# A change to a kernel

A Trainium2 kernel in raw Bass. Each change is traced through the code before it is run; then its result is given, and at the end why.

## The inputs

From the reference program:

~~~python
kernel_name = 'mk_prb_d1_jaxref_r4_610d8c'
~~~

The reference program's inputs, by name, type and shape:

~~~text
L0_attn_x: float32 [1, 2048, 512]
L0_attn_Wq: float32 [512, 512]
L0_attn_Wkv: float32 [512, 256]
L0_attn_Wo: float32 [512, 512]
L0_attn_bo: float32 [512]
L0_ffn_gate_W_packed: int32 [4096, 256]
L0_ffn_gate_scales: float32 [4096, 16]
L0_ffn_up_W_packed: int32 [4096, 256]
L0_ffn_up_scales: float32 [4096, 16]
L0_ffn_down_W_packed: int32 [512, 2048]
L0_ffn_down_scales: float32 [512, 128]
~~~

## The kernel

This version passes the check below. Parts that the changes do not touch are left out, as marked.

~~~python
from contextlib import ExitStack
import numpy as np
import concourse.bass as bass
from concourse import mybir
F32 = mybir.dt.float32
F32R = mybir.dt.float32r
F16 = mybir.dt.float16
BF16 = mybir.dt.bfloat16
I32 = mybir.dt.int32
ALU = mybir.AluOpType
ACT = mybir.ActivationFunctionType
AX = mybir.AxisListType
RMAX = bass.bass_isa.ReduceOp.max
P = 128
T, C = 2048, 512
HEADS, KVH, HD = 16, 4, 32
REP = HEADS // KVH
MLP = 4096
BLOCK = 32
EPS = 1e-5
KT = C // P
CH = 512
NCH = T // CH
TPC = CH // P
NT = T // P
GROUP = 2 * P
NG = MLP // GROUP
WORDS = GROUP * C // 2 // P
SB = WORDS * 2 // BLOCK
assert NG == HEADS
AUG = 8
NB = 2
XS = 2.0 ** 4
WS = 2.0 ** 8
NIB = 2.0 ** 14
IS = 2.0 ** -10
LIM = 2.0 ** 60
GELU_C = 0.7978845608028654
GELU_A = 0.044715
SLOTS = 48
PV_LAG = 3
def score_blocks():
    out = []
    for c in range(NCH):
        d = TPC * c
        out += [(c, [(j, 0, 0)], CH) for j in range(d + 1)]
        out.append((c, [(d + 1, 0, P), (d + 3, 3 * P, 3 * P)], CH))
        out.append((c, [(d + 2, 0, 2 * P)], 2 * P))
    return out
BLOCKS = score_blocks()
NBLK = len(BLOCKS)
BLK_END = [sum(b[0] <= c for b in BLOCKS) for c in range(NCH)]
MAXP = [(c, i, m) for c in range(NCH) for i in range(TPC) for m in range(c + 1)]
NMAX = len(MAXP)
MAX_END = [sum(m[0] <= c for m in MAXP) for c in range(NCH)]
MAX_PER_SLOT = [2, 2, 2, 2, 2, 2] + [2, 1] * 4 + [2, 1] * 5 + [1]
MAX_AT = [list(range(sum(MAX_PER_SLOT[:s]), sum(MAX_PER_SLOT[:s + 1]))) for s in range(SLOTS)]
assert sum(MAX_PER_SLOT) == NMAX
TURN_MAX_AT = {3: 0, 7: 1, 14: 2, 25: 3}
SCORE_SLOTS = [s for s in range(6, SLOTS) if s - 1 not in TURN_MAX_AT][:NBLK]
SCORE_AT = {s: n for n, s in enumerate(SCORE_SLOTS)}
BLOCKS_BY_TURN = [sum(s <= turn for s in SCORE_SLOTS) for turn in TURN_MAX_AT]
VALUES_AT = {s + PV_LAG: n for s, n in SCORE_AT.items()}
assert max(VALUES_AT) < SLOTS
DECODE_FROM = {26: 0, 31: 1, 36: 2}
DECODE_AT = {s + i: (m, i) for s, m in DECODE_FROM.items() for i in range(5)}
TURN_W_AT = {31: (0, 0), 32: (0, 1), 36: (1, 0), 37: (1, 1), 41: (2, 0), 42: (2, 1)}
RECIP_AT = {20: 0, 21: 1, 22: 2, 23: 3}
ADD_PARTS_AT, NORMALISE_AT = 22, 25
def ffn_pieces():
    out = []
    for w in range(NCH):
        for a in range(2):
            out += [("gate", w, a, 0), ("gate", w, a, 1), ("up", w, a, 0), ("up", w, a, 1)]
            if w:
                out += [("down", w - 1, 2 * a, 0), ("down", w - 1, 2 * a + 1, 0)]
    return out + [("down", NCH - 1, t, 0) for t in range(TPC)]
PIECES = ffn_pieces()
assert len(PIECES) == SLOTS
def build(nc, x, Wq, Wkv, Wo, bo, packed, scales, augq, augk, out):
    x_d = x.rearrange("b t c -> (b t) c")
    out_d = out.rearrange("b t c -> (b t) c")
    q_s = nc.dram_tensor("q_parts", [2, HEADS * HD, T], F32, kind="Internal").ap()
    k_s = nc.dram_tensor("k_parts", [2, KVH * HD, T], F32, kind="Internal").ap()
    v_s = nc.dram_tensor("v_parts", [KVH, P, NT, 2 * HD], F32, kind="Internal").ap()
    aug_s = nc.dram_tensor("aug_rows", [HEADS * AUG, T], F32, kind="Internal").ap()
    o_s = nc.dram_tensor("o_heads", [HEADS + 1, HD, T], F32, kind="Internal").ap()
    with ExitStack() as ctx:
        def sb(name, shape, dt, c=ctx):
            return c.enter_context(nc.sbuf_tensor(name, shape, dt))
        def bank(name, c=ctx):
            return c.enter_context(nc.psum_tensor(name, [P, CH], F32))
        def sem(name):
            return ctx.enter_context(nc.semaphore(name))
# ... lines 95 to 108 left out
def preamble(nc, e):
# ... lines 110 to 113 left out
    with ExitStack() as ctx:
        def sb(name, shape, dt):
            return ctx.enter_context(nc.sbuf_tensor(name, shape, dt))
        def sem(name):
            return ctx.enter_context(nc.semaphore(name))
# ... lines 119 to 142 left out
        turn = [ctx.enter_context(nc.psum_tensor(f"turn{i}", [P, CH], F32)) for i in range(2)]
        proj = [ctx.enter_context(nc.psum_tensor(f"proj{i}", [P, CH], F32)) for i in range(2)]
        vps = ctx.enter_context(nc.psum_tensor("vps", [P, CH], F32))
# ... lines 146 to 172 left out
        NPROJ = KVH + 1
        with nc.Block() as block:
            @block.sync
            def _(sp):
                def load_x(c):
                    if c >= 2:
                        sp.wait_ge(turned, KT * (c - 1))
                    sp.dma_start(xin[c % 2][:], x_d[c * CH:(c + 1) * CH, :].rearrange("(j p) h -> p j h", p=P)
                                 ).then_inc(x_in[c % 2], 16)
# ... lines 182 to 193 left out
                for c in range(NCH):
                    cols = slice(c * CH, (c + 1) * CH)
                    if c + 2 < NCH:
                        load_x(c + 2)
                    for m in range(NPROJ):
# ... lines 199 to 201 left out
                        sp.wait_ge(part_lo, n + 1)
                        sp.dma_start(dst[0, rows, cols], ph[n % 2][:].bitcast(F32)).then_inc(q_out[n % 2], 16)
                        sp.dma_start(dst[1, rows, cols], pl[n % 2][:].bitcast(F32)).then_inc(q_out[n % 2], 16)
                    sp.wait_ge(v_lo, c + 1)
                    for g in range(KVH):
# ... lines 207 to 269 left out
            def _(act):
                def root(c):
                    act.wait_ge(var_done, c + 1)
                    nc.scalar.activation(sd[:], ve[:], ACT.Sqrt).then_inc(sqrt_done, 1)
                root(0)
                for c in range(NCH):
                    cols = slice(c * CH, (c + 1) * CH)
                    if c >= 2:
                        act.wait_ge(v_sum, c - 1)
                    for k in range(KT):
                        n = KT * c + k
                        act.wait_ge(turned, n + 1)
                        nc.scalar.activation(xt[c % 2][:, k, :], turn[n % 2][:], ACT.Copy).then_inc(xt_done, 1)
                        nc.scalar.activation(xh[:, k, cols], turn[n % 2][:], ACT.Copy, scale=XS).then_inc(xh_done, 1)
                    if c + 1 < NCH:
                        root(c + 1)
                    for m in range(NPROJ):
                        n = NPROJ * c + m
                        act.wait_ge(projected, n + 1)
                        if n >= 2:
                            act.wait_ge(q_out[n % 2], 32 * (n // 2))
                        nc.scalar.activation(ph[n % 2][:], proj[n % 2][:], ACT.Copy,
                                             scale=float(np.float32(1 / np.sqrt(np.float32(HD)))) if m < KVH else 1.0
                                             ).then_inc(part_hi, 1)
# ... lines 294 to 296 left out
                    nc.scalar.activation(vt[:, :, :, 0, :], vps[:].rearrange("p (j g d) -> p j g d", j=TPC, g=KVH),
                                         ACT.Copy).then_inc(v_hi, 1)
            @block.vector
            def _(dve):
                steps = [0]
                def link(ins):
                    steps[0] += 1
                    ins.then_inc(dve_step, 1)
                    dve.wait_ge(dve_step, steps[0])
# ... lines 306 to 328 left out
                def powers(src, dst, idst, step):
                    link(nc.vector.tensor_reduce(dst, src, AX.X, ALU.max))
                    link(nc.vector.tensor_reduce(idst, src, AX.X, ALU.min))
                    link(nc.vector.scalar_tensor_tensor(dst, idst, -1.0, dst, ALU.mult, ALU.max))
                    link(nc.vector.tensor_scalar(dst, dst, 1 / LIM, LIM, ALU.max, ALU.min))
                    link(nc.vector.tensor_scalar(dst.bitcast(I32), dst.bitcast(I32), 0x7F800000, None, ALU.bitwise_and))
                    link(nc.vector.tensor_scalar(idst.bitcast(I32), dst.bitcast(I32), -1.0, float(254 << 23),
                                                 ALU.mult, ALU.add))
# ... lines 337 to 370 left out
                for c in range(NCH):
                    cols = slice(c * CH, (c + 1) * CH)
                    for k in range(KT):
                        n = KT * c + k
                        dve.wait_ge(xh_done, n + 1)
                        nc.vector.scalar_tensor_tensor(xl[:, k, cols], turn[n % 2][:], XS, xh[:, k, cols],
                                                       ALU.mult, ALU.subtract).then_inc(xl_done, 1)
                    if c + 1 < NCH:
# ... lines 379 to 394 left out
def main_loop(nc, e):
# ... lines 396 to 399 left out
    with ExitStack() as ctx:
        def sb(name, shape, dt):
            return ctx.enter_context(nc.sbuf_tensor(name, shape, dt))
        def bank(name):
            return ctx.enter_context(nc.psum_tensor(name, [P, CH], F32))
        def sem(name):
            return ctx.enter_context(nc.semaphore(name))
        raw = [sb(f"raw{m}", [P, WORDS], I32) for m in range(3)]
        dec = sb("dec", [P, 2, WORDS], I32)
        wf = sb("wf", [P, 2 * WORDS], F32)
        wh = [sb(f"wh{b}", [P, 3, 2, C], F16) for b in range(2)]
        wl = [sb(f"wl{b}", [P, 3, 2, C], F16) for b in range(2)]
        cur = [sb(f"cur{b}", [P, 6], F32) for b in range(2)]
        gl = [sb(f"gl{a}", [P, CH], F32) for a in range(2)]
        prod = [sb(f"prod{a}", [P, CH], F32) for a in range(2)]
        ih = [sb(f"ih{b}", [P, 2, CH], F16) for b in range(2)]
        il = [sb(f"il{b}", [P, 2, CH], F16) for b in range(2)]
        qst = sb("qst", [P, NCH, CH], F32R)
        kst = [sb(f"kst{b}", [P, T], F32R) for b in range(2)]
        vst = [sb(f"vst{b}", [P, NT, 3 * HD], F32R) for b in range(2)]
        PR, PP = 3, 4
        p32 = [sb(f"p32_{i}", [P, CH], F32) for i in range(PR)]
        phi = [sb(f"phi{i}", [P, CH], F32R) for i in range(PP)]
        plo = [sb(f"plo{i}", [P, CH], F32R) for i in range(PP)]
        mxp = [sb(f"mxp{i}", [P, TPC, NCH], F32) for i in range(2)]
        mxc = sb("mxc", [P, TPC], F32)
        nmx = sb("nmx", [P, TPC, NB], F32)
        bhi = sb("bhi", [NB, CH], F32R)
        keep = sb("keep", [NB, 1], F32)
        oraw = [sb(f"oraw{i}", [3 * HD, CH], F32) for i in range(2)]
        o3 = [sb(f"o3_{b}", [P, 3, CH], F32) for b in range(2)]
        gate_ps, up_ps, turn_ps, max_ps, score_ps, o_ps = (
            bank(n) for n in ("gate_ps", "up_ps", "turn_ps", "max_ps", "score_ps", "o_ps"))
        down_ps = [bank(f"down_ps{i}") for i in range(2)]
        pair_ps = (max_ps, turn_ps)
        raw_in = [sem(f"raw_in{m}") for m in range(3)]
        kv_in = [sem(f"kv_in{b}") for b in range(2)]
        q_in = [sem(f"q_in{c}") for c in range(NCH)]
        const_in = sem("const_in")
        const_r = sem("const_r")
        keep_in = sem("keep_in")
        o_out = [sem(f"o_out{i}") for i in range(2)]
        on_out = sem("on_out")
        o3_ones = sem("o3_ones")
        recip_done = sem("recip_done")
        osum_done = sem("osum_done")
        on_done = sem("on_done")
        gate_done = sem("gate_done")
        up_done = sem("up_done")
        down_done = sem("down_done")
        max_done = sem("max_done")
        maxt_done = sem("maxt_done")
        score_done = sem("score_done")
        pv_done = sem("pv_done")
        wturn_done = sem("wturn_done")
        square_done = sem("square_done")
        inner_done = sem("inner_done")
        tanh_done = sem("tanh_done")
        gelu_done = sem("gelu_done")
        prod_done = sem("prod_done")
        ih_done = sem("ih_done")
        il_done = sem("il_done")
        exp_done = sem("exp_done")
        phi_done = sem("phi_done")
        plo_done = sem("plo_done")
        bhi_done = sem("bhi_done")
        brow_done = sem("brow_done")
        oraw_done = sem("oraw_done")
        red_done = sem("red_done")
        mxc_done = sem("mxc_done")
        nmx_done = sem("nmx_done")
        acc_done = sem("acc_done")
        cur_done = sem("cur_done")
        dec_step = sem("dec_step")
        wf_done = sem("wf_done")
        wh_done = sem("wh_done")
        wl_done = sem("wl_done")
        def loop(eng, body):
            with eng.Fori(0, HEADS // 2) as pair:
                for par in range(2):
                    body(pair * 2 + par, par, pair)
        SEEDED = (gelu_done, prod_done, acc_done, red_done, brow_done, exp_done, oraw_done, plo_done, il_done,
                  pv_done, down_done, mxc_done, maxt_done, square_done, on_done, on_out, *o_out)
        def after(signals):
            return signals + 1
        def since(base, k, ring):
            return base + max(k - ring + 1, 0)
        GU = 2 * NCH
        ND = NCH * TPC
        def decode_step(dve, m, step, g, before):
            if step == 0:
                dve.wait_ge(raw_in[m], (before + 1) * 16)
                nc.vector.tensor_scalar(dec[:, 0], raw[m][:], 28, 19, ALU.logical_shift_left,
                                        ALU.arith_shift_right).then_inc(dec_step, 1)
            if step == 1:
                nc.vector.tensor_scalar(dec[:, 1], raw[m][:], 24, 19, ALU.logical_shift_left,
                                        ALU.arith_shift_right).then_inc(dec_step, 1)
            if step == 2:
                dve.wait_ge(dec_step, before * 9 + m * 3 + 2)
                nc.vector.tensor_scalar(dec[:].rearrange("p a w -> p (a w)"), dec[:].rearrange("p a w -> p (a w)"),
                                        0x8E00, None, ALU.bitwise_and).then_inc(dec_step, 1)
            if step >= 3:
                b = step - 3
                if b == 0:
                    dve.wait_ge(dec_step, before * 9 + m * 3 + 3)
                    dve.wait_ge(wturn_done, before * 6 + 2 * m)
                codes = dec[:, b].bitcast(F16).rearrange("p (s j two) -> p s j two", j=BLOCK // 2, two=2)[:, :, :, 0]
                nc.vector.tensor_tensor(
                    wf[:].rearrange("p (s j two) -> p s j two", j=BLOCK // 2, two=2)[:, :, :, b], codes,
                    sc[m][:, bass.ds(g, 1), :].rearrange("p o s -> p (o s)").unsqueeze(2).broadcast_to([P, SB, BLOCK // 2]),
                    ALU.mult).then_inc(wf_done, 1)
        def turn_weights(pe, m, a, before, maxima):
            pe.wait_ge(wf_done, before * 6 + 2 * m + 2)
            if maxima is not None or 2 * m + a >= 2:
                pe.wait_ge(wl_done, before * 6 + 2 * m + a - 1)
            if maxima is not None:
                pe.wait_ge(red_done, after(maxima))
            for k in range(KT):
                at = a * C + k * P if m < 2 else k * GROUP + a * P
                mm = nc.tensor.transpose(pair_ps[a][:, k * P:(k + 1) * P], wf[:, at:at + P], ident[:])
            mm.then_inc(wturn_done, 1)
        def weights_hi(act, m, a, before, b):
            act.wait_ge(wturn_done, before * 6 + 2 * m + a + 1)
            if m == 2:
                act.wait_ge(cur_done, before + 1)
            nc.scalar.activation(wh[b][:, m, a, :], pair_ps[a][:], ACT.Copy,
                                 scale=1.0 if m < 2 else cur[b][:, 4 + a:5 + a]).then_inc(wh_done, 1)
        def weights_lo(dve, m, a, before, b):
            dve.wait_ge(wh_done, before * 6 + 2 * m + a + 1)
            nc.vector.scalar_tensor_tensor(wl[b][:, m, a, :], pair_ps[a][:], 1.0 if m < 2 else cur[b][:, 4 + a:5 + a],
                                           wh[b][:, m, a, :], ALU.mult, ALU.subtract).then_inc(wl_done, 1)
        with nc.Block() as block:
            @block.sync
            def _(sp):
                def load_raw(m, g):
                    if m < 2:
                        src = packed[m].rearrange("(g a p) w -> g p a w", a=2, p=P)[bass.ds(g, 1)]
                        dst = raw[m][:].rearrange("p (a w) -> p a w", a=2)
                    else:
                        src = packed[2].rearrange("(k p) (g w) -> g p k w", p=P, w=GROUP // 2)[bass.ds(g, 1)]
                        dst = raw[m][:].rearrange("p (k w) -> p k w", k=KT)
                    sp.dma_start(dst, src.rearrange("o p a w -> (o p) a w")).then_inc(raw_in[m], 16)
                def load_kv(i, b):
                    g = i // REP
                    for part, at in ((0, HD), (0, 2 * HD), (1, 3 * HD)):
                        sp.dma_start(kst[b][at:at + HD, :].bitcast(F32), k_s[part, bass.ds(g * HD, HD), :]).then_inc(kv_in[b], 16)
                    sp.dma_start(vst[b][:, :, 0:2 * HD].bitcast(F32), v_s[bass.ds(g, 1)].rearrange("o p t d -> (o p) t d")
                                 ).then_inc(kv_in[b], 16)
                def load_q(i, c):
                    cols = slice(c * CH, (c + 1) * CH)
                    sp.dma_start(qst[0:AUG, c, :].bitcast(F32), aug_s[bass.ds(i * AUG, AUG), cols]).then_inc(q_in[c], 16)
                    for part, at in ((0, HD), (1, 2 * HD), (0, 3 * HD)):
                        sp.dma_start(qst[at:at + HD, c, :].bitcast(F32), q_s[part, bass.ds(i * HD, HD), cols]).then_inc(q_in[c], 16)
                sp.dma_start(p32[0][0:AUG, :], augk[:, 0:CH]).then_inc(const_in, 16)
                for m in range(3):
                    load_raw(m, 0)
                for seeded in SEEDED:
                    sp.sem_inc(seeded, 1)
                for c in range(1, NCH):
                    sp.wait_ge(const_r, c)
                    sp.dma_start(p32[0][0:AUG, :], augk[:, c * CH:(c + 1) * CH]).then_inc(const_in, 16)
                sp.wait_ge(const_r, NCH + 3)
                load_kv(0, 0)
                for c in range(NCH):
                    load_q(0, c)
                for m in range(3):
                    sp.wait_ge(wf_done, 2 * m + 2)
                    load_raw(m, 1)
                def body(i, par, pair):
                    nxt = (i + 1) % HEADS
                    sp.wait_ge(pv_done, after(i * NBLK))
                    load_kv(nxt, 1 - par)
                    for c in range(NCH):
                        sp.wait_ge(score_done, i * NBLK + BLK_END[c])
                        load_q(nxt, c)
                        if c:
                            gather_o(i, c - 1, par)
                        if c == 2:
                            store_on(i)
                    for m in range(3):
                        sp.wait_ge(wf_done, (i + 1) * 6 + 2 * m + 2)
                        load_raw(m, (i + 2) % HEADS)
                    gather_o(i, NCH - 1, par)
                def gather_o(i, c, par):
                    sp.wait_ge(oraw_done, after(i * NCH + c + 1))
                    if c == 0:
                        sp.wait_ge(on_done, after(i))
                    for part in range(3):
                        sp.dma_start(o3[par][c * HD:(c + 1) * HD, part, :],
                                     oraw[c % 2][part * HD:(part + 1) * HD, :]).then_inc(o_out[c % 2], 16)
                def store_on(i):
                    sp.wait_ge(on_done, after(i + 1))
                    sp.dma_start(o_s[bass.ds(i, 1)].rearrange("o d (c t) -> (o c) d t", c=NCH), on[:]
                                 ).then_inc(on_out, 16)
# ... lines 594 to 603 left out
            def _(pe):
# ... lines 605 to 607 left out
                def body(i, par, pair):
                    def mlp(s, half):
                        kind, w, a, part = PIECES[s]
                        if kind == "down":
                            n = w * TPC + a
                            dst = down_ps[n % 2]
                            for q in range(3 * half, 3 * half + 3):
                                if q == 0:
                                    pe.wait_ge(ih_done, i * GU + 2 * w + 2)
                                    pe.wait_ge(acc_done, after(since(i * ND, n, 2)))
                                b, term = q // 3, q % 3
                                if term == 2:
# ... lines 620 to 638 left out
                    def maximum(n):
                        c, t, m = MAXP[n]
                        if t == 0 and m == 0:
                            pe.wait_ge(q_in[c], (i + 1) * 64)
                        pe.wait_ge(red_done, after(since(i * NMAX, n, 2)))
                        dst = pair_ps[n % 2]
                        diag = m == c
                        cols = (t + 1) * P if diag else CH
                        mm = nc.tensor.matmul(dst[:, 0:cols], qst[:, c, t * P:(t + 1) * P],
                                                 kst[par][:, m * CH:m * CH + cols], start=True, stop=True)
                        if diag:
                            mm = nc.tensor.matmul(dst[:, cols - P:cols], identb[:], mask_ts[:], start=False,
                                                     stop=True, skip_group_check=True)
                        mm.then_inc(max_done, 1)
                    def turn_max(c):
                        pe.wait_ge(nmx_done, i * NCH + c + 1)
                        pe.wait_ge(exp_done, after(i * NBLK + BLOCKS_BY_TURN[c]))
                        for t in range(TPC):
                            mm = nc.tensor.transpose(score_ps[0:NB, t * P:(t + 1) * P], nmx[:, t, :], ident[:])
                        mm.then_inc(maxt_done, 1)
                    def score(n):
                        c, tiles, _ = BLOCKS[n]
                        if n in BLOCKS_BY_TURN:
                            pe.wait_ge(brow_done, after(i * NCH + BLOCKS_BY_TURN.index(n) + 1))
                        pe.wait_ge(exp_done, after(i * NBLK + n))
                        for at, (j, col, tok) in enumerate(tiles):
                            width = CH - tok
                            diag = j >= TPC * c
                            mm = nc.tensor.matmul(score_ps[:, col:col + width], kst[par][:, j * P:(j + 1) * P],
                                                  qst[:, c, tok:CH], start=True, stop=True,
                                                  skip_group_check=True)
                            if diag:
                                mm = nc.tensor.matmul(score_ps[:, col:col + P], identb[:], mask_st[:], start=False,
                                                      stop=True, skip_group_check=True)
                        mm.then_inc(score_done, 1)
                    def values(n):
                        c, tiles, _ = BLOCKS[n]
                        if n == 0 or BLOCKS[n - 1][0] != c:
                            pe.wait_ge(oraw_done, after(i * NCH + c))
                        pe.wait_ge(phi_done, i * NBLK + n + 1)
                        pe.wait_ge(plo_done, after(i * NBLK + n + 1))
                        for src in (phi, plo):
                            for j, col, tok in tiles:
                                width = CH - tok
                                mm = nc.tensor.matmul(
                                    o_ps[0:3 * HD, tok:CH], vst[par][:, j, :], src[n % PP][:, col:col + width],
                                    start=(j == 0 and src is phi), stop=(n == BLK_END[c] - 1 and src is plo),
                                    skip_group_check=True)
                        mm.then_inc(pv_done, 1)
                    pe.wait_ge(kv_in[par], (pair + 1) * 64)
                    pe.wait_ge(wl_done, (i + 1) * 6)
                    for s in range(SLOTS):
                        if s in SCORE_AT:
                            score(SCORE_AT[s])
                        if MAX_AT[s]:
                            maximum(MAX_AT[s][0])
                        mlp(s, 0)
                        if s in VALUES_AT:
                            values(VALUES_AT[s])
                        if len(MAX_AT[s]) > 1:
                            maximum(MAX_AT[s][1])
                        mlp(s, 1)
                        if s in TURN_MAX_AT:
                            turn_max(TURN_MAX_AT[s])
                        if s in TURN_W_AT:
                            m, a = TURN_W_AT[s]
                            turn_weights(pe, m, a, i + 1, (i + 1) * NMAX)
                loop(pe, body)
            @block.scalar
            def _(act):
                for m in range(3):
                    for a in range(2):
                        weights_hi(act, m, a, 0, 0)
                def body(i, par, pair):
                    def square(n):
                        a = n % 2
                        act.wait_ge(gate_done, i * GU + n + 1)
                        act.wait_ge(prod_done, after(since(i * GU, n, 2)))
                        nc.scalar.activation(gl[a][:], gate_ps[:], ACT.Square,
                                             scale=cur[par][:, a:a + 1]).then_inc(square_done, 1)
                    def tanh(n):
                        a = n % 2
                        act.wait_ge(inner_done, i * GU + n + 1)
                        nc.scalar.activation(gl[a][:], gl[a][:], ACT.Tanh,
                                             scale=cur[par][:, 2 + a:3 + a]).then_inc(tanh_done, 1)
                    def exp(n):
                        cols = BLOCKS[n][2]
                        act.wait_ge(score_done, i * NBLK + n + 1)
                        act.wait_ge(plo_done, after(since(i * NBLK, n, PR)))
                        nc.scalar.activation(p32[n % PR][:, 0:cols], score_ps[:, 0:cols], ACT.Exp).then_inc(exp_done, 1)
                    def max_hi(c):
                        act.wait_ge(maxt_done, after(i * NCH + c + 1))
                        act.wait_ge(brow_done, after(i * NCH + c))
                        nc.scalar.activation(bhi[:], score_ps[0:NB, :], ACT.Copy).then_inc(bhi_done, 1)
                    def o_copy(c):
                        act.wait_ge(pv_done, after(i * NBLK + BLK_END[c]))
                        act.wait_ge(o_out[c % 2], after((i * 2 + c // 2) * 48))
                        nc.scalar.activation(oraw[c % 2][:], o_ps[0:3 * HD, :], ACT.Copy).then_inc(oraw_done, 1)
                    act.wait_ge(cur_done, i + 1)
                    for s in range(SLOTS + 2):
                        if s - 1 in TURN_MAX_AT:
                            max_hi(TURN_MAX_AT[s - 1])
                        if 1 <= s <= SLOTS and PIECES[s - 1][0] == "gate" and PIECES[s - 1][3]:
                            square(2 * PIECES[s - 1][1] + PIECES[s - 1][2])
                        if s in SCORE_AT:
                            exp(SCORE_AT[s])
                        if 2 <= s and PIECES[s - 2][0] == "gate" and PIECES[s - 2][3]:
                            tanh(2 * PIECES[s - 2][1] + PIECES[s - 2][2])
                        if s - 1 in TURN_W_AT:
                            m, a = TURN_W_AT[s - 1]
                            if (m, a) == (0, 0):
                                act.wait_ge(down_done, after(i * ND))
                            weights_hi(act, m, a, i + 1, 1 - par)
                        if VALUES_AT.get(s, -1) + 1 in BLK_END:
                            o_copy(BLOCKS[VALUES_AT[s]][0])
                loop(act, body)
            @block.vector
            def _(dve):
                for b in range(2):
                    nc.vector.memset(kst[b][0:HD, :].bitcast(F32), 0.0).then_inc(keep_in, 1)
                nc.vector.memset(qst[0:HD, :, :].bitcast(F32), 0.0).then_inc(keep_in, 1)
                dve.wait_ge(keep_in, 3)
                for c in range(NCH):
                    dve.wait_ge(const_in, 16 * (c + 1))
                    for b in range(2):
                        last = nc.vector.tensor_copy(kst[b][0:AUG, c * CH:(c + 1) * CH], p32[0][0:AUG, :])
                    last.then_inc(const_r, 1)
                nc.vector.memset(o3[1][:], 1.0).then_inc(o3_ones, 1)
                nc.vector.memset(vst[0][:, :, 2 * HD:].bitcast(F32), 1.0).then_inc(const_r, 1)
                nc.vector.memset(vst[1][:, :, 2 * HD:].bitcast(F32), 1.0).then_inc(const_r, 1)
                nc.vector.tensor_scalar(keep[:], ident[0:NB, 1:2], -1.0, None, ALU.mult).then_inc(const_r, 1)
                nc.vector.tensor_copy(cur[0][:], tab[:, 0, :]).then_inc(cur_done, 1)
                for m in range(3):
                    for step in range(5):
                        decode_step(dve, m, step, 0, 0)
                    for a in range(2):
                        weights_lo(dve, m, a, 0, 0)
                def reciprocals(i, q, b):
                    if q == 0:
                        for o in o_out:
                            dve.wait_ge(o, after(i * NCH // 2 * 48))
                    cols = slice(q * P, (q + 1) * P)
                    nc.vector.reciprocal(o3[b][:, 2, cols], o3[b][:, 2, cols]).then_inc(recip_done, 1)
                def body(i, par, pair):
                    nxt = (i + 1) % HEADS
                    def inner(n):
                        a = n % 2
                        dve.wait_ge(square_done, after(i * GU + n + 1))
                        nc.vector.scalar_tensor_tensor(gl[a][:], gl[a][:], 1.0, gate_ps[:], ALU.add, ALU.mult
                                                       ).then_inc(inner_done, 1)
                    def gelu(n):
                        a = n % 2
                        dve.wait_ge(tanh_done, i * GU + n + 1)
                        nc.vector.scalar_tensor_tensor(gl[a][:], gl[a][:], 1.0, gate_ps[:], ALU.add, ALU.mult
                                                       ).then_inc(gelu_done, 1)
                    def product(n):
                        a = n % 2
                        dve.wait_ge(up_done, i * GU + n + 1)
                        dve.wait_ge(gelu_done, after(i * GU + n + 1))
                        dve.wait_ge(il_done, after(since(i * GU, n, 2)))
                        nc.vector.scalar_tensor_tensor(prod[a][:], gl[a][:], 0.5 * IS / (XS * WS) ** 2, up_ps[:],
                                                       ALU.mult, ALU.mult).then_inc(prod_done, 1)
                    def product_hi(n):
                        w, a = n // 2, n % 2
                        dve.wait_ge(prod_done, after(i * GU + n + 1))
                        if a == 0:
                            dve.wait_ge(down_done, after(i * ND + max(TPC * (w - 1), 0)))
                        nc.vector.tensor_copy(ih[w % 2][:, a, :], prod[a][:]).then_inc(ih_done, 1)
                    def accumulate(n):
                        dve.wait_ge(down_done, after(i * ND + n + 1))
                        nc.vector.tensor_tensor(acc[:, n, :], down_ps[n % 2][:], acc[:, n, :], ALU.add
                                                ).then_inc(acc_done, 1)
                    def reduce(n):
                        c, t, m = MAXP[n]
                        cols = (t + 1) * P if m == c else CH
                        dve.wait_ge(max_done, i * NMAX + n + 1)
                        if t == 0 and m == 0:
                            dve.wait_ge(mxc_done, after(since(i * NCH, c, 2)))
                        nc.vector.tensor_reduce(mxp[c % 2][:, t, m:m + 1], pair_ps[n % 2][:, 0:cols], AX.X, ALU.max
                                                ).then_inc(red_done, 1)
                    def negate_max(c):
                        dve.wait_ge(red_done, after(i * NMAX + MAX_END[c]))
                        nc.vector.tensor_reduce(mxc[:], mxp[c % 2][:, :, 0:c + 1], AX.X, ALU.max).then_inc(mxc_done, 1)
                        dve.wait_ge(mxc_done, after(i * NCH + c + 1))
                        dve.wait_ge(maxt_done, after(i * NCH + c))
                        nc.vector.tensor_scalar(nmx[:], mxc[:].unsqueeze(2).broadcast_to([P, TPC, NB]), -1.0, None,
                                                ALU.mult).then_inc(nmx_done, 1)
                    def max_rows(c):
                        dve.wait_ge(bhi_done, i * NCH + c + 1)
                        nc.vector.scalar_tensor_tensor(qst[0:NB, c, :], bhi[:].bitcast(F32), keep[:, 0:1],
                                                       score_ps[0:NB, :], ALU.mult, ALU.add).then_inc(brow_done, 1)
                    def prob_hi(n):
                        cols = BLOCKS[n][2]
                        dve.wait_ge(exp_done, after(i * NBLK + n + 1))
                        dve.wait_ge(pv_done, after(since(i * NBLK, n, PP)))
                        nc.vector.tensor_copy(phi[n % PP][:, 0:cols], p32[n % PR][:, 0:cols]).then_inc(phi_done, 1)
                    dve.wait_ge(acc_done, after(i * ND))
                    for s in range(SLOTS + 2):
                        if s in RECIP_AT:
                            reciprocals(i, RECIP_AT[s], 1 - par)
                        last = PIECES[s - 1] if 1 <= s <= SLOTS else ("", 0, 0, 0)
                        n = 2 * last[1] + last[2]
                        if last[0] == "down":
                            accumulate(last[1] * TPC + last[2])
                        if s < SLOTS and MAX_AT[s]:
                            reduce(MAX_AT[s][0])
                        if last[0] == "up" and last[3]:
                            product(n)
                        if last[0] == "gate" and last[3]:
                            inner(n)
                        if s < SLOTS and MAX_AT[s] and MAX_AT[s][0] + 1 in MAX_END:
                            negate_max(MAXP[MAX_AT[s][0]][0])
                        if s in SCORE_AT:
                            prob_hi(SCORE_AT[s])
                        if last[0] == "up" and last[3]:
                            product_hi(n)
                        if s - 1 in TURN_MAX_AT:
                            max_rows(TURN_MAX_AT[s - 1])
                        if s < SLOTS and len(MAX_AT[s]) > 1:
                            reduce(MAX_AT[s][1])
                            if MAX_AT[s][1] + 1 in MAX_END:
                                negate_max(MAXP[MAX_AT[s][1]][0])
                        gate = PIECES[s - 2] if 2 <= s else ("", 0, 0, 0)
                        if gate[0] == "gate" and gate[3]:
                            gelu(2 * gate[1] + gate[2])
                        if s == DECODE_FIRST:
                            dve.wait_ge(gelu_done, after(i * GU))
                            dve.wait_ge(square_done, after(i * GU))
                            dve.wait_ge(wl_done, (i + 1) * 6)
                            nc.vector.tensor_copy(cur[1 - par][:], tab[:, bass.ds(nxt, 1), :].rearrange("p o c -> p (o c)")
                                                  ).then_inc(cur_done, 1)
                        if s in DECODE_AT:
                            decode_step(dve, *DECODE_AT[s], nxt, i + 1)
                        if s - 1 in TURN_W_AT:
                            weights_lo(dve, *TURN_W_AT[s - 1], i + 1, 1 - par)
                loop(dve, body)
                for q in range(4):
                    reciprocals(HEADS, q, 1)
            @block.gpsimd
            def _(pool):
                def add_parts(i, b):
                    for o in o_out:
                        pool.wait_ge(o, after(i * NCH // 2 * 48))
                    pool.wait_ge(on_out, after(16 * i))
                    nc.gpsimd.tensor_tensor(on[:], o3[b][:, 0, :], o3[b][:, 1, :], ALU.add).then_inc(osum_done, 1)
                def normalise(i, b):
                    pool.wait_ge(recip_done, 4 * (i + 1))
                    pool.wait_ge(osum_done, i + 1)
                    nc.gpsimd.tensor_tensor(on[:], on[:], o3[b][:, 2, :], ALU.mult).then_inc(on_done, 1)
                def body(i, par, pair):
                    def prob_lo(n):
                        cols = BLOCKS[n][2]
                        pool.wait_ge(phi_done, i * NBLK + n + 1)
                        pool.wait_ge(pv_done, after(since(i * NBLK, n, PP)))
                        nc.gpsimd.tensor_tensor(plo[n % PP][:, 0:cols], p32[n % PR][:, 0:cols],
                                                phi[n % PP][:, 0:cols].bitcast(F32), ALU.subtract).then_inc(plo_done, 1)
                    def product_lo(n):
                        w, a = n // 2, n % 2
                        pool.wait_ge(ih_done, i * GU + n + 1)
                        pool.wait_ge(down_done, after(i * ND + max(TPC * (w - 1), 0)))
                        nc.gpsimd.tensor_tensor(il[w % 2][:, a, :], prod[a][:], ih[w % 2][:, a, :], ALU.subtract
                                                ).then_inc(il_done, 1)
                    for s in range(SLOTS + 1):
                        if s == ADD_PARTS_AT:
                            if par == 0:
                                pool.wait_ge(o3_ones, 1)
                            add_parts(i, 1 - par)
                        if s == NORMALISE_AT:
                            normalise(i, 1 - par)
                        if 1 <= s and PIECES[s - 1][0] == "up" and PIECES[s - 1][3]:
                            product_lo(2 * PIECES[s - 1][1] + PIECES[s - 1][2])
                        if s in SCORE_AT:
                            prob_lo(SCORE_AT[s])
                loop(pool, body)
                add_parts(HEADS, 1)
                normalise(HEADS, 1)
DECODE_FIRST = min(DECODE_FROM)
def epilogue(nc, e):
    x_d, out_d, Wo, bo, o_s = (e[n] for n in ("x_d", "out_d", "Wo", "bo", "o_s"))
    acc, ident, oscale, on = (e[n] for n in ("acc", "ident", "oscale", "on"))
    with ExitStack() as ctx:
        def sb(name, shape, dt):
            return ctx.enter_context(nc.sbuf_tensor(name, shape, dt))
        def sem(name):
            return ctx.enter_context(nc.semaphore(name))
        wo = sb("wo", [P, KVH, C], F32)
        bias = sb("bias", [P, C], F32)
        ones = sb("ones", [P, P], F32)
        diag = sb("diag", [P, KT, P], F32)
        orow = sb("orow", [P, C], F32)
        oc = [sb(f"oc{c}", [P, KVH, CH], F32) for c in range(NCH)]
        xr = [sb(f"xr{c}", [P, TPC, C], F32) for c in range(NCH)]
        row_ps = ctx.enter_context(nc.psum_tensor("row_ps", [P, C], F32))
        YB = 6
        y_ps = [ctx.enter_context(nc.psum_tensor(f"y_ps{i}", [P, C], F32)) for i in range(YB)]
        wo_in = sem("wo_in")
        bias_in = sem("bias_in")
        o_in = [sem(f"o_in{c}") for c in range(NCH)]
        last_in = [sem(f"last_in{c}") for c in range(NCH)]
        x_in2 = [sem(f"x_in2{c}") for c in range(NCH)]
        diag_done = sem("diag_done")
        row_done = sem("row_done")
        orow_done = sem("orow_done")
        xb_done = sem("xb_done")
# ... lines 943 to 947 left out
        with nc.Block() as block:
            @block.sync
            def _(sp):
                def load_heads(c):
                    cols = slice(c * CH, (c + 1) * CH)
                    for g in range(KVH):
                        heads = REP if g < KVH - 1 else REP - 1
                        sp.dma_start(oc[c][0:heads * HD, g, :],
                                     o_s[1 + g * REP:1 + g * REP + heads, :, cols].rearrange("r d t -> (r d) t")
                                     ).then_inc(o_in[c], 16)
                    sp.dma_start(oc[c][(REP - 1) * HD:, KVH - 1, :], on[c * HD:(c + 1) * HD, :]).then_inc(last_in[c], 16)
                def load_x(c):
                    sp.dma_start(xr[c][:], x_d[c * CH:(c + 1) * CH, :].rearrange("(j p) h -> p j h", p=P)
                                 ).then_inc(x_in2[c], 16)
# ... lines 962 to 968 left out
            def _(act):
                for g in range(KVH):
                    for r in range(REP):
                        h = r * KVH + g
                        act.dma_start(wo[r * HD:(r + 1) * HD, g, :], Wo[h * HD:(h + 1) * HD, :]).then_inc(wo_in, 16)
                for n in range(NT):
                    act.wait_ge(y_read, n + 1)
                    act.dma_start(out_d[n * P:(n + 1) * P, :], xr[n // TPC][:, n % TPC, :]).then_inc(out_done, 16)
                act.wait_ge(out_done, 16 * NT)
            @block.tensor
            def _(pe):
                def project(n, g):
                    c, t = n // TPC, n % TPC
                    mm = nc.tensor.matmul(y_ps[n % YB][:], oc[c][:, g, t * P:(t + 1) * P], wo[:, g, :],
                                          start=(g == 0), stop=(g == KVH - 1))
                    if g == KVH - 1:
                        mm.then_inc(y_done, 1)
# ... lines 986 to 1006 left out
            def _(pool):
                pool.wait_ge(bias_in, 16)
                for c in range(NCH):
                    pool.wait_ge(x_in2[c], 16)
                    nc.gpsimd.tensor_tensor(xr[c][:], xr[c][:], bias[:].unsqueeze(1).broadcast_to([P, TPC, C]), ALU.add
                                            ).then_inc(xb_done, 1)
# ... lines 1013 to 1034 left out
def _round12(v):
    m, ex = np.frexp(np.asarray(v, np.float64))
    return np.ldexp(np.rint(m * 4096) / 4096, ex)
# ... lines 1038 to 1055 left out
_INS = ["L0_attn_x", "L0_attn_Wq", "L0_attn_Wkv", "L0_attn_Wo", "L0_attn_bo", "L0_ffn_gate_W_packed",
        "L0_ffn_gate_scales", "L0_ffn_up_W_packed", "L0_ffn_up_scales", "L0_ffn_down_W_packed", "L0_ffn_down_scales"]
def kernel(**inputs):
# ... lines 1059 to 1065 left out
    for name, a in given.items():
        arrays[f"in_{name}_dram"] = a
        ap[name] = nc.dram_tensor(f"in_{name}_dram", a.shape, mybir.dt.from_np(a.dtype), kind="ExternalInput").ap()
    out = nc.dram_tensor("out_0_dram", (1, T, C), F32, kind="ExternalOutput").ap()
# ... lines 1070 to 1075 left out
~~~

## The check

Each version is built for the chip and then run in the instruction-level simulator with its race detector on. The run must end, and the outputs must be finite and agree with the reference within bounds. A version can fail by a data race, a semaphore race, a deadlock, NaN or inf, wrong values, a read of memory that it has not written, or a refusal by the build. The simulator fills memory that was never written with NaN and refuses most reads of bytes that still belong to an earlier tile.

## Change 1, to the kernel above

~~~diff
--- before.py
+++ after.py
@@ -489,6 +489,8 @@
         def decode_step(dve, m, step, g, before):
             if step == 0:
                 dve.wait_ge(raw_in[m], (before + 1) * 16)
+                if m or not isinstance(before, int):
+                    dve.wait_ge(wf_done, before * 6 + 2 * m)
                 nc.vector.tensor_scalar(dec[:, 0], raw[m][:], 28, 19, ALU.logical_shift_left,
                                         ALU.arith_shift_right).then_inc(dec_step, 1)
             if step == 1:
@@ -726,6 +728,11 @@
                         act.wait_ge(score_done, i * NBLK + n + 1)
                         act.wait_ge(plo_done, after(since(i * NBLK, n, PR)))
                         nc.scalar.activation(p32[n % PR][:, 0:cols], score_ps[:, 0:cols], ACT.Exp).then_inc(exp_done, 1)
+                    def prob_hi(n):
+                        cols = BLOCKS[n][2]
+                        act.wait_ge(exp_done, after(i * NBLK + n + 1))
+                        act.wait_ge(pv_done, after(since(i * NBLK, n, PP)))
+                        nc.scalar.activation(phi[n % PP][:, 0:cols], p32[n % PR][:, 0:cols], ACT.Copy).then_inc(phi_done, 1)
                     def max_hi(c):
                         act.wait_ge(maxt_done, after(i * NCH + c + 1))
                         act.wait_ge(brow_done, after(i * NCH + c))
@@ -749,6 +756,8 @@
                             if (m, a) == (0, 0):
                                 act.wait_ge(down_done, after(i * ND))
                             weights_hi(act, m, a, i + 1, 1 - par)
+                        if s in SCORE_AT:
+                            prob_hi(SCORE_AT[s])
                         if VALUES_AT.get(s, -1) + 1 in BLK_END:
                             o_copy(BLOCKS[VALUES_AT[s]][0])
                 loop(act, body)
@@ -827,11 +836,6 @@
                         dve.wait_ge(bhi_done, i * NCH + c + 1)
                         nc.vector.scalar_tensor_tensor(qst[0:NB, c, :], bhi[:].bitcast(F32), keep[:, 0:1],
                                                        score_ps[0:NB, :], ALU.mult, ALU.add).then_inc(brow_done, 1)
-                    def prob_hi(n):
-                        cols = BLOCKS[n][2]
-                        dve.wait_ge(exp_done, after(i * NBLK + n + 1))
-                        dve.wait_ge(pv_done, after(since(i * NBLK, n, PP)))
-                        nc.vector.tensor_copy(phi[n % PP][:, 0:cols], p32[n % PR][:, 0:cols]).then_inc(phi_done, 1)
                     dve.wait_ge(acc_done, after(i * ND))
                     for s in range(SLOTS + 2):
                         if s in RECIP_AT:
@@ -842,18 +846,16 @@
                             accumulate(last[1] * TPC + last[2])
                         if s < SLOTS and MAX_AT[s]:
                             reduce(MAX_AT[s][0])
+                        if s - 1 in TURN_MAX_AT:
+                            max_rows(TURN_MAX_AT[s - 1])
                         if last[0] == "up" and last[3]:
                             product(n)
                         if last[0] == "gate" and last[3]:
                             inner(n)
                         if s < SLOTS and MAX_AT[s] and MAX_AT[s][0] + 1 in MAX_END:
                             negate_max(MAXP[MAX_AT[s][0]][0])
-                        if s in SCORE_AT:
-                            prob_hi(SCORE_AT[s])
                         if last[0] == "up" and last[3]:
                             product_hi(n)
-                        if s - 1 in TURN_MAX_AT:
-                            max_rows(TURN_MAX_AT[s - 1])
                         if s < SLOTS and len(MAX_AT[s]) > 1:
                             reduce(MAX_AT[s][1])
                             if MAX_AT[s][1] + 1 in MAX_END:
~~~

### Trace

1. Hunks in order.
- `decode_step`, step 0: adds `dve.wait_ge(wf_done, before * 6 + 2 * m)` before the write of `dec[:, 0]`.
- ACT body: new `prob_hi`, an `ACT.Copy` from `p32[n % 3]` to F32R `phi[n % 4]`; waits on `exp_done`, `pv_done`; increments `phi_done`.
- ACT slot loop: calls `prob_hi` after `weights_hi`, before `o_copy`.
- DVE body: `prob_hi` is removed, with its waits on `exp_done` and `pv_done`.
- DVE slot loop: `max_rows` moves ahead of `product`, `inner`, `negate_max` (`qst[0:NB]`, `bhi`, `score_ps`, `brow_done`).

2. Can the `wf_done` wait be met? Each matrix adds 2, in steps 3 and 4, on DVE itself. Prologue: m=0 skips it, m=1 needs 2, m=2 needs 4. Trip i=0: 6, 8, 10. Trip i=15: 96, 98, 100. All these increments precede the wait in DVE's stream, and `before` is a register expression in the loop, like the neighbouring waits.

3. Schedule. Blocks per chunk are 3, 7, 11, 15, so NBLK=36 and `BLK_END`=[3,10,21,36]. `SCORE_SLOTS` omits 8, 15, 26: blocks 0,1 at slots 6,7; 2..7 at 9..14; 8..17 at 16..25; 18..35 at 27..44. `values(n)` comes three slots later, the last at 47.

4. ACT `prob_hi(n)`, accesses. The read of `p32` follows `exp_done >= i*36+n+2`, which is `exp(n)` complete with the seed. The overwrite of `phi[n % 4]` waits for `values(n-4)`: n=4, i=0 needs 2, the seed plus `values(0)`. Pool's read of `phi` in `prob_lo(n-4)` precedes `plo_done`, which `values(n-4)` waits on. The overwrite of `p32` by `exp(n+3)` waits on `plo_done` for n, and that follows `phi_done` for n. `phi_done` keeps one producer and 36 increments per trip. SBUF to SBUF on ACT is legal, and an ACT Copy into an F32R tile is already printed: `bhi`.

5. Can ACT's new `pv_done` wait close a cycle? With block n at slot s, block n-4 scored at s-4 or earlier, so its `values` is at PE slot s-1 or earlier. PE's `values(n)` at s+3 needs `phi` from ACT's slot s. The `o_copy` stall after `prob_hi` needs PE's `values` of the same slot, whose `phi` came three slots before; the dependencies all point backwards.

6. What did the removed DVE waits order? `exp_done` for n implies `score_done` for n, so DVE learned PE's progress from them. The DVE writes with no PE wait of their own are the candidates. `negate_max`, `product_hi`, `accumulate` and `max_rows` carry their own waits. `decode_step` step 3 writes `wf` after `wturn_done >= before*6+2m`, which covers the earlier transposes. `weights_lo` writes `wl[1-par][:, m, a]` after `wh_done`; that follows `wturn_done` of this trip, and for a matmul reader the Trainium skill, "TensorE: Matmul & The Clock Gate", states that matmuls complete in program order. The old readers lie a whole trip back.

7. The `cur[1-par]` copy at s=26. Its last readers are the previous trip's `square` and `tanh`, covered by `square_done` and `gelu_done` waits, and `weights_hi`/`weights_lo` with b=1-par two trips back, covered by `wl_done >= (i+1)*6`.

8. Same-engine ordering on DVE. `dec[:, 0]` is rewritten after step 4's reads; the new wait makes that explicit, and step 1's write of `dec[:, 1]` comes behind it. `wf` overwrites and `gl`/`prod` accesses are guarded through `wturn_done`, `square_done`, `il_done`. `reciprocals` writes `o3[b][:, 2]` after `o_out`; the DMAs for c=0 wait on `on_done`.

9. PSUM use by DVE. `reduce` reads `pair_ps` after `max_done`. `weights_lo` reads it after `wh_done`, so ACT's read has finished. `inner` and `gelu` follow ACT's `square` and `tanh`. `max_rows(c)` reads `score_ps[0:NB]` after `bhi_done`; `max_hi` follows `maxt_done`, and `turn_max` waits on `exp_done` for `BLOCKS_BY_TURN` = [0,2,8,18]. The next `score` (n=0,2,8,18) waits on `brow_done`, so the bank stays exclusive.

10. Does the earlier `max_rows` deadlock? It runs at slots 4, 8, 15, 26 and needs `turn_max` at PE slots 3, 7, 14, 25, hence `negate_max(c)` earlier on DVE. `MAX_END`=[4,12,24,40]. Reduce 3 is the second of slot 1, reduce 11 the second of slot 5. Slots 6..13 hold 12 maxima, so 23 is the single one in slot 13; slots 14..24 hold 16, so 39 is in slot 24. Every `negate_max` precedes its `max_rows`. PE's slot s-1 work depends on DVE work up to slot s-1 and `accumulate`, which still comes first: a down piece n waits on `accumulate(n-2)`, from earlier slots. The write of `qst[0:NB, c]` follows the maxima of chunk c through `nmx_done`. The gate and up waits in `mlp` are left out.

11. Values. Values. Whatever rounding ACT applies to `phi`, `plo = p32 - phi` carries the remainder.

12. Weighing. No race, cycle or illegal operand appeared. The riskiest new access is ACT's overwrite of `phi[n % PP]`, closed by `act.wait_ge(pv_done, after(since(i * NBLK, n, PP)))`. The residual risk is an ordering the removed DVE waits gave to unprinted `mlp` lines. The version should pass.

Verdict before the run: it passes the check (chance of passing: 82 in 100).

### Result

The version passed the check.

## Why change 1 passed

A near version failed with a data race:

~~~text
RaceCondition: Single-core race (core 0)
WRITE(dec) without proper synchronization with prior op READ(dec) which is DVE instruction #281, but this WRITE is only synchronized with DVE instructions through #279.
Prior Instruction I-4726 : DVE TensorTensor out=[dt.float32@wf_set+1:[[1024, 128], [2, 512]]] in=[dt.float16@dec_set+1024:[[2048, 128], [2, 512]], dt.float32@sc0_set:R[DVE_tmp_4718][[512, 128], [1, 32], [0, 16]]] op=AluOpType.mult  update:S[wf_done]++1
[cut]
~~~

From that version to this one:

~~~diff
--- before.py
+++ after.py
@@ -490,4 +490,6 @@
             if step == 0:
                 dve.wait_ge(raw_in[m], (before + 1) * 16)
+                if m or not isinstance(before, int):
+                    dve.wait_ge(wf_done, before * 6 + 2 * m)
                 nc.vector.tensor_scalar(dec[:, 0], raw[m][:], 28, 19, ALU.logical_shift_left,
                                         ALU.arith_shift_right).then_inc(dec_step, 1)
~~~

The weakest place was DVE's rewrite of `dec` in `decode_step`. Step 0 writes `dec[:, 0]`, step 1 writes `dec[:, 1]`, and the previous matrix's steps 3 and 4 read those halves in the `tensor_tensor` into `wf` that increments `wf_done`. The message names that reader at `dec_set+1024`, likely `dec[:, 1]` in step 4; the cut hides the writer, likely step 1. The rule comes from the message: a DVE write after a DVE read needs synchronisation; queue order does not count. The Trainium skill, "VectorE: DVE Perf Modes", measures only same-engine read-after-write; chip harm from this write-after-read is not run.

The original kernel has the same lines. Matrix 0 decodes at slots 26..30, and matrix 1 starts at 31. Matrix 1's step 1 rewrites `dec[:, 1]` at slot 32. There DVE's `prob_hi`, ahead of `decode_step`, waited on `exp_done` for block 23, whose `score` PE issues after the `turn_weights` of slot 31 has waited on `wf_done` for matrix 0's step 4; that carried the order. With `prob_hi` on ACT that chain is gone. `dve.wait_ge(wf_done, before * 6 + 2 * m)` replaces it: 8 for m=1 in trip 0, counting matrix 0's steps 3 and 4, and step 1 queues behind that wait.

The trace in hindsight. The forecast was right. Steps 2 and 8 decided it: the `wf_done` counts 2, 4; 6, 8, 10; 96, 98, 100 recount correctly, and step 8 placed the `dec[:, 1]` write behind the wait. Step 8 is true in time but names the wrong reader: "`dec[:, 0]` is rewritten after step 4's reads"; `dec[:, 0]` is read in step 3 (b=0), and step 4 reads `dec[:, 1]`. Step 6 did not list `dec` among writes exposed by the removal, and step 12 ranked `phi` riskiest; the near version shows `dec` was the exposed access. Step 10 rested on left-out `mlp` waits; the pass settles that doubt for the simulator.

To carry over. When an instruction moves off an engine in raw Bass, list that engine's later writes to buffers it also reads and check which were ordered only through the departed waits. Each needs a wait that covers the reader, such as one on the reader's semaphore, or an explicit drain.
